# A change to a kernel

A Trainium2 kernel in raw Bass. Each change is traced through the code before it is run; then its result is given, and at the end why.

## The inputs

From the reference program:

~~~python
kernel_name = 'mk_prb_d1_jaxref_r8_b8db9f'
~~~

The reference program's inputs, by name, type and shape:

~~~text
L0_attn_x: float32 [4, 512, 256]
L0_attn_Wq: float32 [256, 256]
L0_attn_Wk: float32 [256, 16]
L0_attn_Wv: float32 [256, 16]
L0_attn_Wo: float32 [256, 256]
L0_attn_bo: float32 [256]
L0_ffn_router_w: float32 [256, 64]
L0_ffn_router_bias: float32 [64]
L0_ffn_wg: float32 [64, 256, 64]
L0_ffn_wu: float32 [64, 256, 64]
L0_ffn_wd: float32 [64, 64, 256]
L0_ffn_swg: float32 [2, 256, 256]
L0_ffn_swu: float32 [2, 256, 256]
L0_ffn_swd: float32 [2, 256, 256]
~~~

## The kernel

This version passes the check below. Parts that the changes do not touch are left out, as marked.

~~~python
import itertools
from contextlib import ExitStack
import numpy as np
import concourse.bass as bass
from concourse import mybir
B, L, D = 4, 512, 256
H, HD = 16, 16
ROT = HD // 4
WINDOW = 64
ROPE_BASE = 10000.0
MASKED = -1.0e9
E, F, TOPK = 64, 64, 4
S, HS = 2, 256
P = 128
NT = B * L // P
TPB = L // P
NC = D // P
QB = P // WINDOW
NBLK = NT * TOPK + E - 1
GS = 4
NGRP = -(-NBLK // GS)
NQK = (H + 1) * HD
NPROJ = NQK + HD + E
# ... lines 24 to 34 left out
WE = 2 * NC * F
# ... lines 36 to 38 left out
def layout_constants():
# ... lines 40 to 44 left out
    f32 = {
        "ident": np.eye(P),
        "cos": rows(np.cos(theta)),
        "sin": rows(np.sin(theta)),
        "ends": np.tile(P * np.arange(E), (P, 1)),
# ... lines 50 to 83 left out
SEMAPHORES = (
    "x0 x1 x2 x3 edges picks c32 router wproj c16 bias scattered wsh wshd wo v1_0 v1_1 v1_2 v1_3 placed0 placed1 bo base_stored "
    "w0 w1 w2 w3 w4 w5 w6 w7 wdn0 wdn1 wdn2 wdn3 wdn4 wdn5 wdn6 wdn7 acc0 acc1 acc2 acc3 xrow0 xrow1 xrow2 xrow3 xrow4 xrow5 xrow6 xrow7 y0 y1 out "
    "x_T kvr proj q_T k_T by_query max_T by_key weighted o_T a_T shared projected g_T up down "
    "totals ranked expert_row attended "
    "root normed_act xT_out logit proj_q kv_out expo q_part q_out exp aT th gT_out silu y_out "
    "stats moments var scaled rs normed biased route member totals_read rank_read slots rows "
    "q_left diag wslice shifted gate k_out k_near o_out max mpart max_out rden a_tok ah hs h y_out_dve gT_dve expert_read with_x based sum "
    "v_fill fill prep roped k_split weights down_weights x_bo "
).split() + [f"fetched{T}" for T in range(NT - 1)] + [f"last_fetched{k}" for k in range(TOPK)]
# ... lines 94 to 109 left out
def build(nc, x, Wq, Wk, Wv, Wo, bo, router_w, router_bias, wg, wu, wd, swg, swu, swd, c32, c16, edges, w32, w16, out):
# ... lines 111 to 113 left out
    ctx = ExitStack()
    s = {n: ctx.enter_context(nc.semaphore("s_" + n)) for n in SEMAPHORES}
    def sb(name, shape, dt=f32):
        return ctx.enter_context(nc.sbuf_tensor(name, shape, dt))
    def in_steps(v, *dims):
        return bass.AP(v.tensor, v.offset, [list(v.ap[0])] + [list(d) for d in dims])
    psum = ctx.enter_context(nc.psum_tensor("bank", [P, 8 * 512], f32))
    bank = [psum[:, i * 512:(i + 1) * 512] for i in range(8)]
    cf, cb = sb("cf", [P, c32.shape[1]]), sb("cb", [P, c16.shape[1]], bf16)
    xnT = sb("xnT", [P, NC, NT * P])
    wall = sb("wall", [P, E * WE])
    wdn = sb("wdn", [P, E * P])
    xall = sb("xall", [P, NT * TOPK * D])
    spare = sb("spare", [P, 5760])
    bias_sb = sb("bias_sb", [P, E])
    slot_i, y_row = sb("slot_i", [P, NT, TOPK], i32), sb("y_row", [P, NT, TOPK], i32)
    gate = sb("gate", [P, NT, TOPK])
    wslice = sb("wslice", [1, 3, P], i32)
    small = sb("small", [P, 1152])
    unread = sb("unread", [P, 1])
    base_d = nc.dram_tensor("base_d", (NT, P, D), f32, kind="Internal").ap()
    xs_d = nc.dram_tensor("xs_d", (NT * P * TOPK, D), f32, kind="Internal").ap()
    y_d = nc.dram_tensor("y_d", (NBLK * P, D), f32, kind="Internal").ap()
    k32, k16 = columns(cf, w32), columns(cb, w16)
    ident, identb = k32["ident"], k16["identb"]
# ... lines 139 to 144 left out
    total, ends, starts, cmp = sm.take(E), sm.take(E), sm.take(2 * E), sm.take(E)
# ... lines 146 to 151 left out
    EG = 8
    GW = EG * WE
    x_b = x.rearrange("b (t p) d -> b p t d", p=P)
    xio = Region(wall[:, 6 * GW:])
    x_in = [xio.take(TPB * D).rearrange("p (t d) -> p t d", d=D) for _ in range(B)]
    early = Region(spare)
    x_n = [early.take(TPB * D).rearrange("p (t d) -> p t d", d=D) for _ in range(B)]
    ar = Region(xall)
# ... lines 160 to 171 left out
    SCORES_AT = ar.o // D
# ... lines 173 to 178 left out
    a_tok = ar.take(D)
# ... lines 180 to 184 left out
    wo_sb = ar.take(NC * D).rearrange("p (c d) -> p c d", c=NC)
    rt = Region(wdn)
    logit = rt.take(NT * E).rearrange("p (t e) -> p t e", e=E)
    biased = rt.take(NT * (E + TOPK)).rearrange("p (t e) -> p t e", e=E + TOPK)
    left_over = rt.take(NT * (E + TOPK)).rearrange("p (t e) -> p t e", e=E + TOPK)
    assert rt.o >= 3 * EG * P
    member = rt.take(NT * E, bf16).rearrange("p (t e) -> p t e", e=E)
    lifted = rt.take(NT * E).rearrange("p (t e) -> p t e", e=E)
    expo = rt.take(NT * E).rearrange("p (t e) -> p t e", e=E)
    pos8 = rt.take(NT * 8).rearrange("p (t k) -> p t k", k=8)
    gate8 = rt.take(NT * 8).rearrange("p (t k) -> p t k", k=8)
    expert, gate_of = [rt.take(NT * TOPK).rearrange("p (t k) -> p t k", k=TOPK) for _ in range(2)]
    kN = rt.take(3 * NQG * P, bf16).rearrange("p (a u n) -> p a u n", a=3, u=NQG)
    near_of = lambda T: 0 if T % TPB == 0 else 1 + (T - T // TPB - 1) % 2
    bo_sb = rt.take(D)
    same = rt.take(NT * TOPK * TOPK).rearrange("p (t k i) -> p t k i", k=TOPK, i=TOPK)
    NX, NW = 8, 4
    rg = Region(spare)
    wcur = [rg.take(WE) for _ in range(NW)]
# ... lines 204 to 212 stand in the diff
    picks = yb[0][0:MROWS * NQG, 0:2, :].rearrange("p j d -> p (j d)").bitcast(bf16).rearrange("p (u n) -> p u n", n=P)
    aTb = yb[1][:, 0, :].rearrange("p (c n) -> p c n", c=NC)
    ob = yb[1][:, 1, :]
    XB = NT * TOPK
    x_half = [xall[:, c * P:] for c in range(NC)]
    wall_v = wall[:, :].rearrange("p (e n) -> p e n", n=WE)
    wdn_v = wdn[:, :].rearrange("p (e d) -> p e d", d=P)
    GN = GT * P
    af = Region(xall)
    wsh = af.take(NC * 2 * S * HS).rearrange("p (c g n f) -> p c g n f", c=NC, g=2, n=S)
    wshd = af.take(FC * D).rearrange("p (k d) -> p k d", k=FC)
    LATE_AT = af.o // D + E - 1
    acc = af.take(NT * D).rearrange("p (t d) -> p t d", t=NT)
    ACC_AT = af.o // D + E - 1
    hs = [af.take(FC * GN).rearrange("p (k n) -> p k n", k=FC) for _ in range(2)]
    th, ah = [af.take(GN) for _ in range(2)], [af.take(GN) for _ in range(2)]
    yk = wall[:, 0:NT * TOPK * D].rearrange("p (t k d) -> p t k d", t=NT, k=TOPK)
# ... lines 230 to 234 left out
    LOADS = {"wproj": 3 * 16, "wsh": 2 * S * 16, "wo": 4 * 16, "w": 2 * NC * 16, "wdn": 2 * 16}
# ... lines 236 to 238 left out
    def shared_units():
        for i in range(NHID):
            yield "hidden", i
# ... lines 242 to 247 left out
    shared_bank = lambda T: bank[5 + T % 2][:, 0:D]
    FETCH_FIRST = 4
    SUM_FIRST = (10, 11, 12)
    FIRST = 10
# ... lines 252 to 255 left out
    NORM = ((0,), (1,), (2, 3))
    on_act = lambda T: T % TPB >= TPB // 2
    ready = lambda T: (s["normed_act" if on_act(T) else "normed"], T // TPB * (TPB // 2) + T % (TPB // 2) + 1)
    AHEAD = (2,)
    LATE_TILES = (((3,), (), (4, 5), (6,)), ((7,), (), (), (8,))) + tuple(((), (), (t,), ()) for t in range(9, NT))
    late_tile = lambda T, i: LATE_TILES[T][i] if T < len(LATE_TILES) else ()
    proj_bank = lambda T: bank[5 if T in (4, 6) else 7]
    KVR = P
    KV_AT = 2
    kvr_of = lambda T: psum[:, KV_AT * 512 + T * KVR:KV_AT * 512 + (T + 1) * KVR]
    kvr_of_tiles = lambda lo, hi: psum[:, KV_AT * 512 + lo * KVR:KV_AT * 512 + hi * KVR].rearrange("p (t n) -> p t n", n=KVR)
    BUSY = 18
    in_group = lambda G: range(G * GS, min((G + 1) * GS, NBLK))
    up_bank_of = lambda G: bank[1 + G % 2]
# ... lines 270 to 276 stand in the diff
        wide_reader = []
        def wide_free():
            if wide_reader:
                sem, n = wide_reader[-1]
                pe.wait_ge(sem, n)
        def small_free():
            if small_reader:
                sem, n = small_reader[-1]
                pe.wait_ge(sem, n)
        def transpose_x(T):
            b, t = divmod(T, TPB)
            if T == 0:
                pe.wait_ge(s["c32"], 16)
            sem, n = ready(T)
# ... lines 291 to 293 left out
            pe.transpose(bank[T % 2][:, 0:P], x_n[b][:, t, 0::NC], ident)
            pe.transpose(bank[T % 2][:, P:2 * P], x_n[b][:, t, 1::NC], ident).then_inc(s["x_T"], 1)
        def keys_and_logits(T):
# ... lines 297 to 300 left out
            for c in range(NC):
                ins = pe.matmul(kvr_of(T)[:, 0:2 * HD + E], xnT[:, c, T * P:(T + 1) * P], wproj[:, c, H * HD:],
# ... lines 303 to 313 left out
        def project(T):
# ... lines 315 to 319 left out
            elif T == 6:
# ... lines 321 to 415 left out
        def tokens(T):
            pe.wait_ge(s["o_out"], T + 1)
            small_free()
            for g in range(4):
                ins = pe.transpose(small_bank[:, g * P:(g + 1) * P], oT[:, g, :], ident)
            ins.then_inc(s["o_T"], 1)
            small_reader.append((s["a_tok"], T + 1))
        def attention(T):
            pe.wait_ge(s["a_tok"], T + 1)
            for c in range(NC):
                ins = pe.transpose(small_bank[:, c * P:(c + 1) * P], a_tok[:, c * P:(c + 1) * P], ident)
            ins.then_inc(s["a_T"], 1)
            small_reader.append((s["aT"], T + 1))
        def project_out(T):
            if T == 0:
                pe.wait_ge(s["wo"], LOADS["wo"])
            pe.wait_ge(s["aT"], T + 1)
            wide_free()
            for c in range(NC):
                ins = pe.matmul(bank[7][:, 0:D], aTb[:, c, :], wo_sb[:, c, :], start=c == 0, stop=c == NC - 1)
            ins.then_inc(s["attended"], 1)
            wide_reader.append((s["with_x"], T + 1))
        def totals():
            small_free()
            for i in range(2):
                pe.wait_ge(s["member"], i + 1)
                for t in range(8):
                    ins = pe.matmul(small_bank[:, i * E:(i + 1) * E], k16["ones"], member[:, 8 * i + t, :],
# ... lines 444 to 446 left out
        def rank(i):
# ... lines 448 to 452 left out
            ranks = bank[2 + i][:, :].rearrange("p (t e) -> p t e", e=E)
            pe.matmul(ranks, k16["before"], here, start=True, stop=False, skip_group_check=True)
            for t in range(7):
                pe.matmul(ranks[:, t + 1:, :], k16["ones"], member[:, 8 * i + t, :].unsqueeze(1).to_broadcast([P, 7 - t, E]),
# ... lines 457 to 463 left out
        def hidden(i, half):
            g, k = divmod(i, FC)
            ex, f0 = divmod(k * P, HS)
            if half == 0:
                if i == 0:
                    pe.wait_ge(s["wsh"], LOADS["wsh"])
                if i == 2:
                    pe.wait_ge(s["y_out"], 2 * NGRP - 2)
                    pe.wait_ge(s["y_out_dve"], 2)
                if i >= 3:
                    pe.wait_ge(s["hs"], i - 2)
            for c in range(NC):
                ins = pe.matmul((gate_bank(i), up_bank(i))[half], wsh[:, c, half, ex, f0:f0 + P],
                                xnT[:, c, g * GN:(g + 1) * GN], start=c == 0, stop=c == NC - 1)
            if half == 1:
                ins.then_inc(s["shared"], 1)
        def shared():
            for kind, i in shared_units():
                if kind == "hidden":
                    if i > 0:
                        hidden(i, 0)
                        hidden(i, 1)
# ... lines 486 to 496 left out
        def turn(b):
            pe.wait_ge(s[f"xrow{b % NX}"], (b // NX + 1) * 16)
            if b >= 2:
                sem, n = turned(b - 2)
                pe.wait_ge(sem, n)
            elif b == 0:
                pe.wait_ge(s["max"], XT(NT - 1))
            else:
                pe.wait_ge(s["q_out"], 2 * NT)
            o = turn_bank(b)
            for c in range(NC):
                ins = pe.transpose(o[:, c * P:(c + 1) * P], xrow[b % NX][:, c::NC], ident)
            ins.then_inc(s["g_T"], 1)
        def turns(lo, hi):
            for b in range(lo, hi):
                turn(b)
        block_reg = [[ctx.enter_context(pe.register(f"block{n}_{i}")) for i in range(GS)] for n in range(2)]
        def find(G):
            if G == 0:
                pe.wait_ge(s["wslice"], 1)
            pe.load(block_reg[G % 2], wslice[0:1, 2, G * GS:(G + 1) * GS])
        def up(i):
            G, j = divmod(i, GS)
            if i == GS:
                pe.wait_ge(s["exp"], XT(NT - 1))
# ... lines 522 to 527 stand in the diff
                ins = pe.matmul(up_bank_of(G)[:, j * P:(j + 1) * P], wcur[i % NW][:, c * 2 * F:(c + 1) * 2 * F],
                                x_half[c][:, bass.ds(o, P)], start=c == 0, stop=c == NC - 1)
            ins.then_inc(s["up"], 1)
        def ups(G):
            for i in in_group(G):
                up(i)
        def down(G):
            if G == 0:
                pe.wait_ge(s["o_out"], NT)
                pe.wait_ge(s["exp"], XT(NT - 1))
            if G == 1:
                pe.wait_ge(s["aT"], NT)
                pe.wait_ge(s["with_x"], NT)
            pe.wait_ge(s["h"], G + 1)
            pe.wait_ge(s["down_weights"], in_group(G).stop)
            if G >= 2:
                pe.wait_ge(s["y_out"], 2 * (G - 1))
            for i in in_group(G):
                j = i % GS
                for half, o in enumerate(y_banks(G)):
                    rows64 = slice(half * F, (half + 1) * F)
                    ins = pe.matmul(o[:, j * P:(j + 1) * P], hT[G % 2][rows64, j * P:(j + 1) * P],
                                    down_weights_of(G)[j][rows64, :],
                                    start=True, stop=True)
                    if i == in_group(G).stop - 1:
                        ins.then_inc(s["down"], 1)
# ... lines 554 to 570 left out
        for T in range(NT):
# ... lines 572 to 611 left out
            if 1 < T < NT - 1:
                project_out(T - 2)
# ... lines 614 to 617 left out
        project_out(NT - 3)
        turns(0, 2)
        scores(NT - 1, 1, 0)
        tokens(NT - 2)
        scores(NT - 1, 1, 1)
        weigh(NT - 1, 0)
        turns(2, 4)
        weigh(NT - 1, 1)
        attention(NT - 2)
        turns(4, 6)
        project_out(NT - 2)
        tokens(NT - 1)
        find(0)
        up(0)
        up(1)
        turns(6, 8)
        up(2)
# ... lines 635 to 657 stand in the diff
        act.dma_start(cf[:, :], c32).then_inc(s["c32"], 16)
        act.dma_start(wproj[:, :, NQK + HD:], rows(router_w)).then_inc(s["router"], 16)
        def root(n):
            ts = slice(NORM[n][0] * TPB, (NORM[n][-1] + 1) * TPB)
            act.wait_ge(s["var"], n + 1)
            act.activation(newt[:, ts], var[:, ts], ACT.Sqrt).then_inc(s["root"], 1)
        def normalize(T):
            b, t = divmod(T, TPB)
            n = min(b, 2)
            act.wait_ge(s["scaled"], 2 * n + 2)
            act.activation(x_n[b][:, t, :], x_in[b][:, t, :], ACT.Identity, bias=newt[:, T:T + 1],
                           scale=rstd[:, T:T + 1]).then_inc(s["normed_act"], 1)
        def copy_xT(T):
            act.wait_ge(s["x_T"], T + 1)
            act.activation(xnT[:, :, T * P:(T + 1) * P], bank[T % 2][:, 0:D].rearrange("p (c n) -> p c n", c=NC),
# ... lines 673 to 681 left out
        def copy_logits(i):
            act.wait_ge(s["biased"], i + 1)
            act.activation(logit[:, 8 * i:8 * i + 8, :], kvr_of_tiles(8 * i, 8 * i + 8)[:, :, 2 * HD:2 * HD + E],
# ... lines 685 to 710 left out
        def attention(T):
            act.wait_ge(s["a_T"], T + 1)
            if T:
                act.wait_ge(s["attended"], T)
            act.activation(aTb, small_bank[:, 0:D].rearrange("p (c n) -> p c n", c=NC), ACT.Copy).then_inc(s["aT"], 1)
# ... lines 716 to 718 left out
        def shared():
            for i in range(NHID):
                act.wait_ge(s["shared"], i + 1)
                if i >= 2:
                    act.wait_ge(s["ah"], i - 1)
                act.activation(th[i % 2], gate_bank(i), ACT.Tanh, scale=0.5).then_inc(s["th"], 1)
        def turn(b):
            if b == 1:
                act.wait_ge(s["q_left"], 2 * NT)
                act.wait_ge(s["weighted"], QB * (NT - 2))
            elif b == FIRST + 1:
                act.wait_ge(s["k_T"], NT)
                act.wait_ge(s["q_T"], 2 * NT)
                act.wait_ge(s["proj"], NT)
                act.wait_ge(s["weighted"], QB * NT)
            elif b in (SCORES_AT, SCORES_AT + 1):
# ... lines 735 to 740 stand in the diff
            n = len(in_group(G)) * P
            act.wait_ge(s["up"], in_group(G).stop)
            if G:
                act.wait_ge(s["h"], G)
            act.activation(sg[0:F, 0:n], up_bank_of(G)[0:F, 0:n], ACT.Silu).then_inc(s["silu"], 1)
        def copy_y(G):
            n = len(in_group(G))
            act.wait_ge(s["down"], 2 * (G + 1))
            if G == 1:
                act.wait_ge(s["base_stored"], NT * 16)
            if G >= 2:
                act.wait_ge(s[f"y{G % 2}"], G // 2 * 16)
            for half, o in enumerate(y_banks(G)[0:2 if G < NGRP - 2 else 1]):
                act.activation(yb[G % 2][:, 0:n, half * P:(half + 1) * P], o[:, 0:n * P].rearrange("p (j d) -> p j d", d=P),
                               ACT.Copy).then_inc(s["y_out"], 1)
        act.wait_ge(s["v_fill"], 3)
        act.activation(unread[:, :], v1[:, 0, 0:1], ACT.Sqrt)
# ... lines 758 to 796 left out
        for T in range(NT):
# ... lines 798 to 823 left out
            if T == 0:
                act.wait_ge(s["c32"], 16)
                act.activation(unread[:, :], ident[:, 0:1], ACT.Exp)
            if T == EXPONENTS:
                exponents()
        scores(NT - 1, 0, 0)
        scores(NT - 1, 0, 1)
        turn(1)
        scores(NT - 1, 1, 0)
        scores(NT - 1, 1, 1)
        act.activation(unread[:, :], ident[:, 0:1], ACT.Silu)
        turn(3)
        attention(NT - 2)
        turn(5)
        turn(7)
# ... lines 839 to 857 stand in the diff
        def rs(ins):
            rs_n[0] += 1
            ins.then_inc(s["rs"], 1)
            dve.wait_ge(s["rs"], rs_n[0])
        def statistics(b, tiles):
            dve.wait_ge(s[f"x{b}"], 16)
            for t in tiles:
                dve.bn_stats(stats[:, b % 2 * TPB + t, :], x_in[b][:, t, :]).then_inc(s["stats"], 1)
        def moments(b):
            for t in range(TPB):
                dve.wait_ge(s["stats"], b * TPB + t + 1)
                dve.bn_aggr(mv[:, b * TPB + t, :], stats[:, b % 2 * TPB + t, :]).then_inc(s["moments"], 1)
        def variance(n):
            ts = slice(NORM[n][0] * TPB, (NORM[n][-1] + 1) * TPB)
# ... lines 872 to 951 left out
        def add_x(T):
            b, t = divmod(T, TPB)
            dve.wait_ge(s["attended"], T + 1)
            dve.wait_ge(s["x_bo"], T + 1)
            if T:
                dve.wait_ge(s["base_stored"], T * 16)
            dve.tensor_tensor(ob, bank[7][:, 0:D], x_in[b][:, t, :], ALU.add).then_inc(s["with_x"], 1)
        def turn(b):
            if b == 0:
                dve.wait_ge(s["q_part"], 3 * NT)
                dve.wait_ge(s["k_T"], NT)
                dve.wait_ge(s["weighted"], QB * (NT - 2))
            elif b == FIRST:
                dve.wait_ge(s["q_T"], 2 * NT)
                dve.wait_ge(s["proj"], NT)
                dve.wait_ge(s["weighted"], QB * NT)
            elif b in (SCORES_AT, SCORES_AT + 1):
# ... lines 969 to 974 stand in the diff
        def chain(ins):
            route_n[0] += 1
            ins.then_inc(s["route"], 1)
            dve.wait_ge(s["route"], route_n[0])
        over_k = lambda v: v.unsqueeze(2).to_broadcast([P, NT, TOPK])
        def routing():
            dve.wait_ge(s["bias"], 16)
            dve.wait_ge(s["c32"], 16)
            dve.wait_ge(s["c16"], 16)
            chain(dve.memset(biased[:, :, E:], BEYOND))
            for i in range(2):
                ts = slice(8 * i, 8 * i + 8)
                dve.wait_ge(s["kvr"], ts.stop)
                dve.wait_ge(s["kv_out"], 2 * (i + 1))
                dve.tensor_tensor(biased[:, ts, 0:E], kvr_of_tiles(ts.start, ts.stop)[:, :, 2 * HD:2 * HD + E],
                                  bias_sb[:, :].unsqueeze(1).to_broadcast([P, 8, E]), ALU.add).then_inc(s["biased"], 1)
                dve.wait_ge(s["biased"], i + 1)
                for t in range(8 * i, 8 * i + 8):
                    ins = dve.max(top8[:, t, :], biased[:, t, 0:E])
                chain(ins)
                chain(dve.memset(top8[:, ts, TOPK:], BEYOND))
# ... lines 996 to 999 left out
                dve.tensor_tensor(member[:, ts, :], left_over[:, ts, 0:E], biased[:, ts, 0:E],
# ... lines 1001 to 1003 left out
            dve.tensor_copy(starts, small_bank[:, 0:2 * E].rearrange("p (i e) -> p i e", i=2)).then_inc(s["totals_read"], 1)
# ... lines 1005 to 1012 left out
            for i in range(2):
                ts = slice(8 * i, 8 * i + 8)
                dve.wait_ge(s["ranked"], i + 1)
                dve.tensor_tensor(lifted[:, ts, :], bank[2 + i][:, :].rearrange("p (t e) -> p t e", e=E),
                                  starts[:, i, :].unsqueeze(1).to_broadcast([P, 8, E]), ALU.add).then_inc(s["rank_read"], 1)
# ... lines 1018 to 1021 left out
                dve.tensor_scalar(slot_i[:, ts, :], pos8[:, ts, 0:TOPK], -LIFT, None, ALU.add).then_inc(s["slots"], 1)
# ... lines 1023 to 1026 left out
            chain(dve.tensor_scalar(blk_expert, blk_expert, float(E - 1), None, ALU.min))
            chain(dve.tensor_scalar(diag, ident, blk_expert, None, ALU.mult))
            dve.memset(onesf, 1.0).then_inc(s["diag"], 1)
            yield
            for i in range(4):
# ... lines 1032 to 1035 left out
                if i == 1:
                    dve.wait_ge(s["logit"], 2)
                    chain(dve.tensor_reduce(emax, logit, AX.X, ALU.max))
                    dve.tensor_tensor(expo, logit, emax.unsqueeze(2).to_broadcast([P, NT, E]),
                                      ALU.subtract).then_inc(s["shifted"], 1)
                    yield
            chain(dve.tensor_copy(expert, arg8[:, :, 0:TOPK]))
            chain(dve.tensor_scalar(pos8[:, :, 0:TOPK], pos8[:, :, 0:TOPK], -LIFT, None, ALU.add))
            dve.scalar_tensor_tensor(y_row[:, :, :], expert, float(P), pos8[:, :, 0:TOPK], ALU.mult,
# ... lines 1045 to 1062 left out
            chain(dve.tensor_copy(gate_of, arg8[:, :, 0:TOPK]))
            by_slot = lambda v: v.unsqueeze(3).to_broadcast([P, NT, TOPK, TOPK])
            by_size = lambda v: v.unsqueeze(2).to_broadcast([P, NT, TOPK, TOPK])
            chain(dve.tensor_tensor(same, by_slot(expert), by_size(gate_of), ALU.is_equal))
            chain(dve.tensor_tensor(same, same, by_size(gate8[:, :, 0:TOPK]), ALU.mult))
# ... lines 1068 to 1078 left out
            chain(dve.tensor_scalar(wslice[0:1, 0, :], erow[0:1, :], float(WE), None, ALU.mult))
            yield
            chain(dve.tensor_scalar(wslice[0:1, 1, :], erow[0:1, :], float(P), None, ALU.mult))
            chain(dve.scalar_tensor_tensor(diag[0:1, :], erow[0:1, :], -1.0, k16["ramp"][0:1, :], ALU.mult, ALU.add))
            chain(dve.tensor_scalar(diag[0:1, :], diag[0:1, :], float(NT * TOPK - 1), None, ALU.min))
            dve.tensor_scalar(wslice[0:1, 2, :], diag[0:1, :], float(D), None, ALU.mult).then_inc(s["wslice"], 1)
        def hidden(G):
            n = len(in_group(G)) * P
            dve.wait_ge(s["silu"], G + 1)
            if G >= 2:
                dve.wait_ge(s["down"], 2 * (G - 1))
            for half in (slice(0, F), slice(F, P)):
                ins = dve.tensor_tensor(hT[G % 2][half, 0:n], up_bank_of(G)[F:P, 0:n], sg[0:F, 0:n], ALU.mult)
            ins.then_inc(s["h"], 1)
        def copy_last_y(G):
            n = len(in_group(G))
            dve.wait_ge(s["down"], 2 * (G + 1))
            dve.wait_ge(s[f"y{G % 2}"], G // 2 * 16)
            dve.tensor_copy(yb[G % 2][:, 0:n, P:2 * P], y_banks(G)[1][:, 0:n * P].rearrange("p (j d) -> p j d", d=P)).then_inc(s["y_out_dve"], 1)
# ... lines 1098 to 1107 left out
        def add_shared(T):
            dve.wait_ge(s[f"acc{T // TPB}"], 16)
            if T in SUM_FIRST:
                dve.wait_ge(s["sum"], TOPK * (T + 1))
            dve.wait_ge(s["projected"], T + 1)
            dve.tensor_tensor(acc[:, T, :], acc[:, T, :], shared_bank(T), ALU.add).then_inc(s["based"], 1)
        def sum_up(T):
# ... lines 1115 to 1119 left out
            if T < NT - 1:
                dve.wait_ge(s[f"fetched{T}"], TOPK * 16)
            for k in range(TOPK):
                if T == NT - 1:
                    dve.wait_ge(s[f"last_fetched{k}"], 16)
                if k:
                    dve.wait_ge(s["sum"], TOPK * T + k)
# ... lines 1127 to 1152 left out
        next(route)
        leave(1, 0)
        next(route)
# ... lines 1156 to 1158 left out
        next(route)
        for T in range(NT):
            steps = route_at(T)
# ... lines 1162 to 1168 left out
            for _ in range(steps[0]):
                next(route, None)
            maxima(T, 1)
            split(T)
            for _ in range(steps[1]):
                next(route, None)
# ... lines 1175 to 1177 left out
            for _ in range(steps[2]):
                next(route, None)
            if T + 1 < NT:
                near(T + 1)
            if T:
                output(T - 1)
            if T > 1 and T < NT - 1:
                add_x(T - 2)
        turn(0)
        add_x(NT - 3)
        tokens(NT - 2)
        turn(2)
        output(NT - 1)
        turn(4)
        add_x(NT - 2)
        tokens(NT - 1)
# ... lines 1194 to 1210 stand in the diff
            if i >= FC:
                add_shared(i - FC)
                sum_up(i - FC)
        shared_hidden(NHID - 2)
        sum_up(10)
        shared_hidden(NHID - 1)
        sum_up(11)
        add_shared(10)
        add_shared(11)
        sum_up(12)
        add_shared(12)
        add_shared(13)
        sum_up(13)
        add_shared(14)
        add_shared(15)
        sum_up(14)
        sum_up(15)
    def gpsimd(pool):
# ... lines 1229 to 1273 left out
            yield
            prep(pool.tensor_tensor(rope[1], x12, over(k32["sin"]), ALU.mult))
            yield
            pool.tensor_tensor(x12[:, :, 0], rope[0][:, :, 0], rope[1][:, :, 1], ALU.subtract)
            yield
            pool.tensor_tensor(x12[:, :, 1], rope[0][:, :, 1], rope[1][:, :, 0], ALU.add).then_inc(s["roped"], 1)
            yield
        def scatter():
            pool.wait_ge(s["normed"], NT // 2)
            pool.wait_ge(s["normed_act"], NT // 2)
            for T in range(NT):
                b, t = divmod(T, TPB)
                pool.wait_ge(s["slots"], T // (NT // 2) + 1)
                for k in range(TOPK):
# ... lines 1288 to 1322 stand in the diff
            pool.wait_ge(s["normed"], (b + 1) * TPB // 2)
            pool.wait_ge(s["normed_act"], (b + 1) * TPB // 2)
            for t in range(TPB):
                pool.tensor_tensor(x_in[b][:, t, :], x_in[b][:, t, :], bo_sb, ALU.add).then_inc(s["x_bo"], 1)
        def rotate_whole(T):
            for _ in rotate(T):
                pass
        add_bias(0)
        rotate_whole(0)
        prepare_k(0)
        rotate_whole(1)
        prepare_k(1)
        prepare_k(2)
        rotate_whole(2)
        rotate_whole(3)
        prepare_k(3)
        rotate_whole(4)
        for b in range(1, B):
            add_bias(b)
        slots = scatter()
        for T in range(NT):
            pieces = rotate(T + TPB) if 0 < T < NT - TPB else iter(())
            if T:
                for i in range(SCATTERED_AT(T)):
                    if i < 2:
                        pool.wait_ge(s["by_query"], PER_T * T + 2 * i + 2)
                    elif i == 2:
                        pool.wait_ge(s["by_key"], PER_T * (T - 1) + 3)
                    else:
                        pool.wait_ge(s["weighted"], QB * (T - 1) + i - 2)
                    next(slots, None)
# ... lines 1354 to 1367 stand in the diff
            pool.indirect_dma_start(out=yk[:, T, k, :], out_offset=None, in_=of,
                                    in_offset=bass.IndirectOffsetOnAxis(ap=y_row[:, T, k:k + 1], axis=0)
                                    ).then_inc(s[f"fetched{T}" if T < NT - 1 else f"last_fetched{k}"], 16)
        pool.wait_ge(s["y0"], NGRP // 2 * 16)
        for T in range(FETCH_FIRST):
            fetch(T, TOPK - 1, y_d[0:(NGRP - 1) * GS * P])
        pool.wait_ge(s["y1"], NGRP // 2 * 16)
        for T in range(NT):
            if T:
                pool.wait_ge(s["shared"], T + 1)
            for k in range(TOPK - 1 if T < FETCH_FIRST else TOPK):
                fetch(T, k, y_d)
    def sync(sp):
        def load_x(b):
            sp.dma_start(x_in[b], x_b[b]).then_inc(s[f"x{b}"], 16)
        def load_experts(groups):
            for i in groups:
                for half in range(2):
                    es = slice(i * EG + half * EG // 2, i * EG + (half + 1) * EG // 2)
                    for g, w in enumerate((wg, wu)):
# ... lines 1388 to 1422 left out
        def load_down(groups):
            for j in groups:
                es = slice(j * EG, (j + 1) * EG)
                if j == E // EG - 2:
                    sp.wait_ge(s["by_key"], XT(NT - 1))
                for h in range(2):
                    sp.dma_start(wdn_v[h * F:(h + 1) * F, es],
                                 wd[es, :, h * P:(h + 1) * P].rearrange("e f d -> f e d")).then_inc(s[f"wdn{j}"], 16)
# ... lines 1431 to 1438 left out
        def store_base(T):
            sp.wait_ge(s["with_x"], T + 1)
            sp.dma_start(base_d[T], ob).then_inc(s["base_stored"], 16)
        def load_block(b):
            if b == 0:
                sp.wait_ge(s["scattered"], NT * TOPK * 16)
                sp.wait_ge(s["gate"], 1)
            if b == NX // 2:
                sp.wait_ge(s["wslice"], 1)
            if b >= NX:
                sp.wait_ge(s["g_T"], b - NX + 1)
            sp.dma_start(xrow[b % NX], xs_d[b * P:(b + 1) * P, :]).then_inc(s[f"xrow{b % NX}"], 16)
        def load_blocks(lo, hi):
            for b in range(lo, hi):
                load_block(b)
# ... lines 1454 to 1459 left out
        for T in range(NT):
            if T == NT - 1:
                sp.wait_ge(s["scattered"], NT * TOPK * 16)
                sp.dma_start(b16_bits(picks.rearrange("p u n -> p (u n)")),
                             edges[0:MROWS * NQG, H * P + 2 * NQG * P:]).then_inc(s["picks"], 16)
                load_blocks(0, NX)
                sp.wait_ge(s["with_x"], 3 * TPB)
                last_group = load_experts((EG - 1,))
                next(last_group)
                next(last_group)
# ... lines 1470 to 1479 left out
            if T == NEXT_DOWN_AT:
                sp.wait_ge(s["gate"], 1)
                loads = load_down(range(3, E // EG - 2))
            if DOWN_AT <= T < DOWN_AT + 3:
                next(first_down)
                next(first_down)
            for _ in range(2 if T < NT - 1 else 0):
                next(loads, None)
            if 1 < T < NT - 1:
                store_base(T - 2)
        load_blocks(NX, 10)
        store_base(NT - 3)
        load_blocks(10, 14)
        store_base(NT - 2)
        loads = load_down(range(E // EG - 2, E // EG))
        for b in (14, 16):
            next(loads)
            next(loads)
            load_blocks(b, b + 2)
        def store_y(G):
            n = len(in_group(G))
            if G < NGRP - 2:
                sp.wait_ge(s["y_out"], 2 * (G + 1))
            else:
                sp.wait_ge(s["y_out"], 2 * (NGRP - 2) + G - (NGRP - 2) + 1)
                sp.wait_ge(s["y_out_dve"], G - (NGRP - 2) + 1)
            sp.dma_start(y_d[G * GS * P:(G * GS + n) * P, :].rearrange("(j p) d -> p j d", p=P),
                         yb[G % 2][:, 0:n, :]).then_inc(s[f"y{G % 2}"], 16)
        def load_late():
            sp.wait_ge(s["up"], LATE_AT)
            for g, w in enumerate((swg, swu)):
                for n in range(S):
                    sp.dma_start(wsh[:, :, g, n, :], rows(w[n])).then_inc(s["wsh"], 16)
                    yield
            sp.dma_start(wshd, swd.rearrange("s (k p) d -> p (s k) d", p=P)).then_inc(s["wshd"], 16)
            yield
        def load_base():
            sp.wait_ge(s["up"], ACC_AT)
            for b in range(B):
                ts = slice(b * TPB, (b + 1) * TPB)
# ... lines 1520 to 1540 stand in the diff
            sp.wait_ge(s["sum"], TOPK * (T + 1))
            sp.wait_ge(s["based"], T + 1)
            sp.dma_start(out_t[T], acc[:, T, :]).then_inc(s["out"], 16)
        sp.wait_ge(s["out"], NT * 16)
    sync(nc.sync)
    tensor(nc.tensor)
    scalar(nc.scalar)
    vector(nc.vector)
    gpsimd(nc.gpsimd)
    ctx.close()
_INS = ["x", "Wq", "Wk", "Wv", "Wo", "bo", "router_w", "router_bias", "wg", "wu", "wd", "swg", "swu", "swd"]
def kernel(**inputs):
    import concourse.bacc as bacc
    from concourse.bass_utils import run_bass_kernel_spmd
    nc = bacc.Bacc("TRN2", target_bir_lowering=False, num_devices=1)
# ... lines 1556 to 1560 left out
    out = nc.dram_tensor("out_0", (B, L, D), mybir.dt.float32, kind="ExternalOutput").ap()
# ... lines 1562 to 1564 left out
~~~

## The check

Each version is built for the chip and then run in the instruction-level simulator with its race detector on. The run must end, and the outputs must be finite and agree with the reference within bounds. A version can fail by a data race, a semaphore race, a deadlock, NaN or inf, wrong values, a read of memory that it has not written, or a refusal by the build. The simulator fills memory that was never written with NaN and refuses most reads of bytes that still belong to an earlier tile.

## Change 1, to the kernel above

~~~diff
--- before.py
+++ after.py
@@ -204,9 +204,10 @@
     used_up = Region(small)
     xrow = [rg.take(D) for _ in range(NX // 2)] + [used_up.take(D) for _ in range(NX // 2)]
     dcur = [used_up.take(P), rg.take(P)] + [cb[:, 2 * i * P:2 * (i + 1) * P].bitcast(f32) for i in range(2)]
-    OTHER_DOWN = NT * TOPK // GS + 1
     dcur_late = [x[:, h * P:(h + 1) * P] for x in xrow[0:2] for h in range(2)]
-    down_weights_of = lambda G: dcur_late if G >= OTHER_DOWN and (G - OTHER_DOWN) % 2 == 0 else dcur
+    dcur_early = [xall[:, (NT * TOPK - 2) * D + i * P:(NT * TOPK - 2) * D + (i + 1) * P] for i in range(GS)]
+    LAST_EARLY = (NT * TOPK - 2 - 10) // (2 * GS) * 2 - 1
+    down_weights_of = lambda G: dcur if G % 2 == 0 else dcur_early if G <= LAST_EARLY else dcur_late
     sg = rg.take(GS * P)
     hT = [rg.take(GS * P) for _ in range(2)]
     yb = [rg.take(GS * D).rearrange("p (j d) -> p j d", d=D) for _ in range(2)]
@@ -270,7 +271,8 @@
     y_banks = lambda G: ((bank[3], bank[5]), (bank[6], bank[7]))[G % 2]
     turn_bank = lambda b: bank[4 * (b % 2)]
     turned = lambda b: (s["gT_dve"] if b % 2 == 0 else s["gT_out"], b // 2 + 1)
-    turns_of = lambda G: [[b for b in range(4 * G + 6 + 2 * k, 4 * G + 8 + 2 * k) if b < XB] for k in range(2)]
+    PAIRS = (NGRP - 2) // 2
+    turns_of = lambda k: [[b for b in range(FIRST + 2 * GS * k + 2 * j, FIRST + 2 * GS * k + 2 * j + 2) if b < XB] for j in range(4)]
     stack_bank = lambda T: bank[4 if T else 7]
     def tensor(pe):
         small_reader = []
@@ -522,6 +524,8 @@
             if i < XB:
                 sem, n = turned(i)
                 pe.wait_ge(sem, n)
+            if j == 0 and G >= 2:
+                pe.wait_ge(s["h"], G - 1)
             pe.wait_ge(s["weights"], i + 1)
             o = pe.snap(block_reg[G % 2][j], min_val=0, max_val=(XB - 1) * D)
             for c in range(NC):
@@ -635,23 +639,25 @@
         up(3)
         attention(NT - 1)
         turns(8, FIRST)
-        for G in range(1, NGRP + 1):
-            if G == NGRP - 1:
-                hidden(0, 0)
-                down(G - 1)
-            if G < NGRP:
+        for k in range(PAIRS):
+            behind = turns_of(k)
+            for n, G in enumerate((2 * k + 1, 2 * k + 2)):
                 find(G)
-                ups(G)
-            if G == 1:
-                project_out(NT - 1)
-            for b in turns_of(G)[0]:
-                turn(b)
-            if G == NGRP:
-                hidden(0, 1)
-            if G != NGRP - 1:
-                down(G - 1)
-            for b in turns_of(G)[1]:
-                turn(b)
+                for j, i in enumerate(in_group(G)):
+                    up(i)
+                    if j % 2:
+                        for b in behind[2 * n + j // 2]:
+                            turn(b)
+                if G == 1:
+                    project_out(NT - 1)
+            down(2 * k)
+            down(2 * k + 1)
+        hidden(0, 0)
+        down(NGRP - 2)
+        find(NGRP - 1)
+        ups(NGRP - 1)
+        hidden(0, 1)
+        down(NGRP - 1)
         pe.wait_ge(s["with_x"], NT)
         shared()
     def scalar(act):
@@ -735,6 +741,8 @@
                 act.wait_ge(s["by_key"], XT(NT - 1))
                 act.wait_ge(s["a_T"], NT)
                 act.wait_ge(s["attended"], NT)
+            elif b == XB - 1:
+                act.wait_ge(s["down"], 2 * (LAST_EARLY + 1))
             act.wait_ge(s["g_T"], b + 1)
             act.activation(xall[:, b * D:(b + 1) * D], turn_bank(b)[:, 0:D], ACT.Copy).then_inc(s["gT_out"], 1)
         def silu(G):
@@ -839,19 +847,20 @@
         silu(0)
         attention(NT - 1)
         turn(9)
-        for G in range(1, NGRP + 1):
-            if G == NGRP - 1:
-                copy_y(G - 1)
-            if G < NGRP:
+        for k in range(PAIRS):
+            behind = turns_of(k)
+            for n, G in enumerate((2 * k + 1, 2 * k + 2)):
+                for b in behind[2 * n][1:]:
+                    turn(b)
                 silu(G)
-            for b in turns_of(G)[0][1:]:
-                turn(b)
-            if G != NGRP - 1:
-                copy_y(G - 1)
-            for b in turns_of(G)[1][1:]:
-                turn(b)
-            if G == NGRP - 1:
-                act.activation(unread[:, :], ident[:, 0:1], ACT.Tanh)
+                for b in behind[2 * n + 1][1:]:
+                    turn(b)
+            copy_y(2 * k)
+            copy_y(2 * k + 1)
+        copy_y(NGRP - 2)
+        silu(NGRP - 1)
+        act.activation(unread[:, :], ident[:, 0:1], ACT.Tanh)
+        copy_y(NGRP - 1)
         shared()
     def vector(dve):
         rs_n = [0]
@@ -969,6 +978,8 @@
                 dve.wait_ge(s["by_key"], XT(NT - 1))
                 dve.wait_ge(s["a_T"], NT)
                 dve.wait_ge(s["attended"], NT)
+            elif b == XB - 2:
+                dve.wait_ge(s["down"], 2 * (LAST_EARLY + 1))
             dve.wait_ge(s["g_T"], b + 1)
             dve.tensor_copy(xall[:, b * D:(b + 1) * D], turn_bank(b)[:, 0:D]).then_inc(s["gT_dve"], 1)
         route_n = [0]
@@ -1194,17 +1205,18 @@
         turn(6)
         hidden(0)
         turn(8)
-        for G in range(1, NGRP + 1):
-            if G == 1:
+        for k in range(PAIRS):
+            behind = turns_of(k)
+            for b in behind[0][:1] + behind[1][:1]:
+                turn(b)
+            hidden(2 * k + 1)
+            if k == 0:
                 add_x(NT - 1)
-            for b in turns_of(G)[0][:1]:
+            for b in behind[2][:1] + behind[3][:1]:
                 turn(b)
-            if G == NGRP - 1:
-                copy_last_y(G - 1)
-            if G < NGRP:
-                hidden(G)
-            for b in turns_of(G)[1][:1]:
-                turn(b)
+            hidden(2 * k + 2)
+        copy_last_y(NGRP - 2)
+        hidden(NGRP - 1)
         copy_last_y(NGRP - 1)
         for i in range(NHID - 2):
             shared_hidden(i)
@@ -1288,35 +1300,32 @@
                     pool.indirect_dma_start(out=xs_d, out_offset=bass.IndirectOffsetOnAxis(ap=slot_i[:, T, k:k + 1], axis=0),
                                             in_=x_n[b][:, t, :], in_offset=None).then_inc(s["scattered"], 16)
                     yield
-        expert_reg, down_reg = [[ctx.enter_context(pool.register(f"{what}{i}")) for i in range(GS)] for what in ("expert", "down")]
-        def pick_weights(G):
-            if G == 0:
-                pool.wait_ge(s["wslice"], 1)
-                pool.wait_ge(s["scattered"], NT * TOPK * 16)
-            pool.load(expert_reg, wslice[0:1, 0, G * GS:(G + 1) * GS])
-            for i in in_group(G):
+        expert_reg, down_reg = [[ctx.enter_context(pool.register(f"{what}{i}")) for i in range(2 * GS)] for what in ("expert", "down")]
+        def find(what, regs, steps):
+            pool.load(regs[0:len(steps)], wslice[0:1, what, steps.start:steps.stop])
+        def pick_weights(steps):
+            for n, i in enumerate(steps):
                 if i < E and i % EG == 0:
                     pool.wait_ge(s[f"w{i // EG}"], LOADS["w"])
                 if i >= NW:
                     pool.wait_ge(s["up"], i - NW + 1)
-                o = pool.snap(expert_reg[i % GS], min_val=0, max_val=(E - 1) * WE)
+                o = pool.snap(expert_reg[n], min_val=0, max_val=(E - 1) * WE)
                 pool.tensor_copy(wcur[i % NW].rearrange("p (c g f) -> p c g f", c=NC, g=2),
                                  wall[:, bass.ds(o, WE)].rearrange("p (g c f) -> p c g f", c=NC, g=2)).then_inc(s["weights"], 1)
-        def pick_down(G):
+        def pick_down(G, regs):
             if G == 0:
                 pool.wait_ge(s["max_T"], NT)
-            elif G < OTHER_DOWN:
-                pool.wait_ge(s["down"], 2 * G)
-            elif G == OTHER_DOWN:
-                pool.wait_ge(s["g_T"], XB)
+            elif G == 1:
+                pool.wait_ge(s["attended"], NT)
             else:
                 pool.wait_ge(s["down"], 2 * (G - 1))
-            pool.load(down_reg, wslice[0:1, 1, G * GS:(G + 1) * GS])
-            for i in in_group(G):
+            if G == LAST_EARLY + 2:
+                pool.wait_ge(s["g_T"], XB - NX + 2)
+            for n, i in enumerate(in_group(G)):
                 if i < E and i % EG == 0:
                     pool.wait_ge(s[f"wdn{i // EG}"], LOADS["wdn"])
-                o = pool.snap(down_reg[i % GS], min_val=0, max_val=(E - 1) * P)
-                pool.tensor_copy(down_weights_of(G)[i % GS], wdn[:, bass.ds(o, P)]).then_inc(s["down_weights"], 1)
+                o = pool.snap(regs[n], min_val=0, max_val=(E - 1) * P)
+                pool.tensor_copy(down_weights_of(G)[n], wdn[:, bass.ds(o, P)]).then_inc(s["down_weights"], 1)
         pool.wait_ge(s["c32"], 16)
         def add_bias(b):
             pool.wait_ge(s["bo"], 16)
@@ -1354,14 +1363,22 @@
                     next(pieces, None)
         for _ in slots:
             pass
-        pick_weights(0)
-        for G in range(1, NGRP + 1):
-            if G == 1:
-                pick_down(0)
-            if G < NGRP:
-                pick_weights(G)
-            if G > 1:
-                pick_down(G - 1)
+        pool.wait_ge(s["wslice"], 1)
+        pool.wait_ge(s["scattered"], NT * TOPK * 16)
+        find(0, expert_reg, in_group(0))
+        pick_weights(in_group(0))
+        for k in range(PAIRS):
+            steps = range(in_group(2 * k + 1).start, in_group(2 * k + 2).stop)
+            find(0, expert_reg, steps)
+            pick_weights(steps)
+            find(1, down_reg, range(in_group(2 * k).start, in_group(2 * k + 1).stop))
+            pick_down(2 * k, down_reg[0:GS])
+            pick_down(2 * k + 1, down_reg[GS:])
+        find(1, down_reg, range(in_group(NGRP - 2).start, NBLK))
+        pick_down(NGRP - 2, down_reg[0:GS])
+        find(0, expert_reg, in_group(NGRP - 1))
+        pick_weights(in_group(NGRP - 1))
+        pick_down(NGRP - 1, down_reg[GS:])
         pool.wait_ge(s["weights"], NBLK)
         pool.wait_ge(s["rows"], 1)
         def fetch(T, k, of):
@@ -1520,21 +1537,32 @@
                 sp.dma_start(acc[:, ts, :], base_d[ts].rearrange("t p d -> p t d")).then_inc(s[f"acc{b}"], 16)
                 yield
         late, base = load_late(), load_base()
-        for G in range(1, NGRP + 1):
-            for bs in turns_of(G):
-                for b in bs:
-                    if b + NX < XB:
-                        load_block(b + NX)
-            if G == 1:
-                store_base(NT - 1)
-            if G < 3:
-                next(last_group)
-            store_y(G - 1)
-            for i in range(GS * G, GS * (G + 1)):
+        def later(G):
+            for i in in_group(G):
                 if i > LATE_AT + 2 and i % 2:
                     next(late, None)
                 if i > ACC_AT + 2 and i % 4 == 0:
                     next(base, None)
+        for k in range(PAIRS):
+            for j, bs in enumerate(turns_of(k)):
+                for b in bs:
+                    if b + NX < XB:
+                        load_block(b + NX)
+                if j == 0 and k:
+                    store_y(2 * k - 1)
+                    later(2 * k - 1)
+                    later(2 * k)
+            if k == 0:
+                store_base(NT - 1)
+                next(last_group)
+                next(last_group)
+            store_y(2 * k)
+        store_y(2 * PAIRS - 1)
+        later(2 * PAIRS - 1)
+        later(2 * PAIRS)
+        store_y(NGRP - 2)
+        later(NGRP - 1)
+        store_y(NGRP - 1)
         for _ in late:
             pass
         for T in range(NT):
~~~

### Trace

1. The hunks in order.
   - Layout: `dcur_early` is four [128,128] tiles in `xall` blocks 62 and 63; `LAST_EARLY` and a new `down_weights_of`.
   - `turns_of` is indexed by pair, and `PAIRS` is added.
   - PE `up`: new wait on `h` when `j == 0 and G >= 2`.
   - PE loop: two groups of ups with turns between, then two downs.
   - Act and DVE `turn`: wait on `down` for blocks 63 and 62. Both loops are reordered.
   - Pool: 8 registers per list, `find`, new waits in `pick_down`, paired order.
   - Sync: loads, `store_y` and late loads are reordered.

2. Constants. NT=16, XB=64, NBLK=127, GS=4, NGRP=32, so PAIRS=15. LAST_EARLY = (62-10)//8*2-1 = 6*2-1 = 11. Even groups use `dcur`, odd 1..11 use `dcur_early`, odd 13..31 use `dcur_late`. `turns_of(0)` is 10..17; `turns_of(5)` is 50..57; `turns_of(6)` is [58,59],[60,61],[62,63],[]; from k=7 all lists are empty. With the earlier turns 0..9, each of the 64 blocks is turned once.

3. Does `dcur_early` overwrite live attention data? `wo_sb` and its neighbours come from `ar = Region(xall)`, and part of that layout is left out. The first write is `pick_down(1)`, behind `pool.wait_ge(s["attended"], NT)`. The last `project_out` is the end of the attention chain and the last reader of `wo_sb`, so the attention data there is dead.

4. Do turns 62 and 63 overwrite weights still being read? Both wait for `down` at 2*(11+1)=24, meaning down(0..11) are complete, which covers each `dcur_early` reader. Is the `elif` hidden by the `SCORES_AT` branch? `a_tok` (one block) and `wo_sb` (two) are taken after `SCORES_AT`, so `SCORES_AT+1` is at most 62, and lower if lines 173 to 184 take anything; the score names suggest they do. Should it be 62, the `attended` wait would replace the `down` wait there. The printed lines do not show that case. PE issues down(10), down(11) at the end of pair 5, and the turns belong to pair 6, so the wait can be met.

5. Can an `up` read blocks 62 or 63 while they hold weights? The offset is block number minus expert, clamped at 63, so up(i) reads block i at most. up(62) and up(63) wait `turned(62)` and `turned(63)`. Early ups cannot reach the region.

6. `dcur_late` lies in `xrow[0:2]`. The last blocks there are 56 and 57. pick_down(13) waits `g_T` at 64-8+2=58, so turns 0..57 are done, and no later load targets slots 0 or 1. That closes the reuse.
   Refills: `pick_down(G)` for G>=2 waits `down` at 2*(G-1), so down(G-2), the previous reader of the same four tiles, has completed.

7. PSUM up banks. The old order had down(G-2), with its `h` wait, ahead of ups(G). Down now trails, so that protection is gone. The replacement `pe.wait_ge(s["h"], G - 1)` covers hidden(G-2), which follows silu(G-2); both are the readers of that bank. up(8) waits h>=1, up(12) waits h>=2. The other banks: turns use 0 and 4, y banks are 3,5 and 6,7. down(2k) waits y_out at 2*(2k-1), so copy_y(2k-2) is done; down(1) keeps the `aT` and `with_x` waits for banks 6 and 7. This is the Trainium skill's rule of guarding PSUM by bank and quadrant, met by semaphores here.

8. Deadlock, pair 0.
   - PE: up4, up5, turns 10, 11, up6, up7, turns 12, 13, project_out(15), up8, up9, turns 14, 15, up10, up11, turns 16, 17, down0, down1.
   - Act: turn11, silu1, turn13, turn15, silu2, turn17, copy_y0, copy_y1.
   - DVE: turn10, turn12, hidden1, add_x15, turn14, turn16, hidden2.
   PE turn14 needs DVE turn12, ahead of any blocked work. PE turn16 needs DVE turn14, behind add_x(15), whose `attended` comes from a project_out issued earlier. hidden2 waits down>=2, from down0, which needs only h>=1. down1 needs h>=2 from hidden1. up11 needs turn 11, done in the first half. No cycle appears.

9. Pool in pair 0: weights 4..11, the last waiting up>=8; up(7) needs only weights 8. Then pick_down(0), and pick_down(1) on `attended`, which needs no down weights. A middle pair, k=6: weights 52..59, last wait up>=56; pick_down(12) waits down>=22, pick_down(13) down>=24, both from pair 5. Nothing is circular.

10. The tail. PE: hidden(0,0), down30, ups31, hidden(0,1), down31. Pool: pick_down(30) before weights 124..126, matching PE. The register load covers blocks 120..126, seven values; pick_down(31) uses registers 4..6. copy_y(30), silu(31), copy_y(31) on Act and the two `copy_last_y` on DVE keep their old sequence. `y_out` reaches 60+2=62, which hidden(2) of the shared part awaits.

11. Sync. Pair k loads b+8 after g_T>=b+1; blocks 10..17 were loaded before the loop and 18..25 in pair 0, so PE pair 1 finds its rows. store_y(2k-1) is issued after only two loads of pair k, before copy_y(2k+1), which waits y1 at 16k. copy_y(2k) waits y0 at 16k, from stores through pair k-1. In pair 0, `store_base(15)` precedes store_y(0), and copy_y(1) waits on it. `last_group` advances twice before store_y(0); part of its code is left out, but its first step already stood before store_y(0) and the second one step later. A wait there on later work would be the only obstacle, and no printed line shows one.

12. Late loads: LATE_AT=12+63=75, ACC_AT=28+63=91. Five late pieces go out at i=79..87, four base pieces at 96..108. Both keep their `up` waits, so nothing moves ahead of a reader. The fetch after `y0` still waits for store_y(30)'s count, and store_y(29) still stands before store_y(30) in the old issue order on one queue; this relation is unaltered by the diff.

13. Build: the new `dcur_early` tiles are written by SBUF fp32 copies on Pool, legal for that engine, with no new SBUF. Eight-register loads and 16 Pool registers are new; the Trainium skill does not say a limit.

14. Weighing: the riskiest access is the Pool write into `xall` blocks 62 and 63, closed by `attended` before and `down` at 24 after. The lost up-bank protection is restored by the `h` wait. No fault is established; residual doubt lies with register limits and hidden lines. The forecast is a pass.

Verdict before the run: it passes the check (chance of passing: 80 in 100).

### Result

The version passed the check. It also gave the right result on a Trainium2 chip.

## Why change 1 passed

A near version failed with a data race:

~~~text
PsumBankConflict: PSUM bank conflict (core 0): PE WRITE(bank) and the earlier Activation READ(bank) both use PSUM bank 1, partitions 0-31, and nothing orders them: the earlier instruction is Activation instruction #286 and engine PE is only synchronized with Activation instructions through #285.
Prior Instruction I-5516 : ACT Activation wait:S[s_h]>=14 out=[dt.float32@spare_set+2176:[[5760, 64], [1, 512]]] in=[dt.float32@bank_set+512:[[4096, 64], [1, 512]], 0, 1, 0] func=ActivationFunctionType.Silu  update:S[s_silu]++1
[cut]
~~~

From that version to this one:

~~~diff
--- before.py
+++ after.py
@@ -525,4 +525,6 @@
                 sem, n = turned(i)
                 pe.wait_ge(sem, n)
+            if j == 0 and G >= 2:
+                pe.wait_ge(s["h"], G - 1)
             pe.wait_ge(s["weights"], i + 1)
             o = pe.snap(block_reg[G % 2][j], min_val=0, max_val=(XB - 1) * D)
~~~

The up banks were the easiest place to break. `up_bank_of` alternates banks 1 and 2, so `ups(G)` may overwrite a bank only after `silu(G-2)` and `hidden(G-2)` have read it.

In the kernel before the change, `down(G-2)` stood before `ups(G)` and waited `h` at G-1. Here both downs follow both groups of a pair. An odd G still has `down(G-2)` ahead of it; an even G has only h≥G-2.

For even G up to 14 the PE turns inside the preceding group happen to help. In pair 6, `turn(60)` waits `turned(58)`, which DVE issues after `hidden(12)`. Pair 7 has no turns, so before group 16 PE knows only h≥14, from `down(13)`.

The near version stops there. Its Activation instruction waits S[s_h]>=14 and reads bank 1, so it is `silu(14)`. The PE write is likely the first `up` of group 16; the printed part of the message gives it no id. The added `pe.wait_ge(s["h"], G - 1)` makes that h≥15, after `hidden(14)`.

The rule, no PE write to a bank that another engine may still be reading, comes from the message and from the Trainium skill's PSUM page.

The trace in hindsight. The forecast was right, and step 7 decided it by naming the bank hazard and the line that closes it. Its "Down now trails, so that protection is gone" is false for odd G: `down(2k-1)` still precedes `ups(2k+1)` and waits h≥2k. Only even G lost it, and the turns cover those up to 14.

Step 8's "needs only h>=1" is false: `down(0)` also waits `o_out`, `exp` and four `down_weights`; no cycle follows.

Steps 3, 4, 5, 11 and 12 lean on left-out lines: the `ar` layout, `SCORES_AT`, the ramp, `last_group` and FC. The pass settles for this version step 11's `last_group` doubt and step 13's register limit, and the chip run gave the right result.

To carry over. When a reordering moves the consumer behind several producer groups, list the waits PE has met before each group's first matmul, including late trips where interleaved work has run out. Check that they cover every reader of the PSUM bank it reuses.
